# A change to a kernel

A Trainium2 kernel in Tile. Each change is traced through the code before it is run; then its result is given, and at the end why.

## The inputs

From the reference program:

~~~python
kernel_name = 'mk_gnn_preln_d1_gnn_r8_c1a144'
def setup_inputs(seed: int=0):
    np.random.seed(seed)
    _w = jnp.asarray
    def _rec_inputs():
        import jax
        import jax.numpy as jnp
        _gk = jax.random.key(seed)
        x = -0.0005121 + 1.001 * jax.random.normal(jax.random.fold_in(_gk, 1), (12500, 64), jnp.float32)
        _s = jax.random.randint(jax.random.fold_in(_gk, 2), (200000,), 0, 12500, jnp.int32)
        _d = jax.random.randint(jax.random.fold_in(_gk, 3), (200000,), 0, 12500, jnp.int32)
        _loop = jnp.arange(12500, dtype=jnp.int32)
        src = jnp.concatenate([_s, _d, _loop])
        dst = jnp.concatenate([_d, _s, _loop])
        _o = jnp.argsort(dst, stable=True)
        src = src[_o]
        dst = dst[_o]
        edge_attr_32 = -9.77346e-05 + 0.999888 * jax.random.normal(jax.random.fold_in(_gk, 12), (412500, 32), jnp.float32)
        return (x, src, dst, edge_attr_32)
    x, src, dst, edge_attr_32 = _rec_inputs()
    def _L0_gnn_setup():
        import jax, jax.numpy as jnp
        import numpy as np
        N_NODES = 6250
        N_EDGES = 200000
        NODE_DIM = 64
        EDGE_DIM = 32
        UNITS = 64
        def _glorot(key, shape):
            fan_in, fan_out = (shape[0], shape[1])
            lim = jnp.sqrt(6.0 / (fan_in + fan_out))
            return jax.random.uniform(key, shape, jnp.float32, -lim, lim)
        key = jax.random.key(seed)
        ks = jax.random.split(key, 16)
        msg_in = 2 * NODE_DIM + EDGE_DIM
        upd_in = NODE_DIM + UNITS
        return {'node_features': jax.random.normal(ks[0], (N_NODES, NODE_DIM), jnp.float32), 'edge_features': jax.random.normal(ks[1], (N_EDGES, EDGE_DIM), jnp.float32), 'senders': jax.random.randint(ks[2], (N_EDGES,), 0, N_NODES, jnp.int32), 'receivers': jnp.sort(jax.random.randint(ks[3], (N_EDGES,), 0, N_NODES, jnp.int32)), 'W1': _glorot(ks[4], (msg_in, UNITS)), 'b1': jnp.zeros((UNITS,), jnp.float32), 'W2': _glorot(ks[5], (UNITS, UNITS)), 'b2': jnp.zeros((UNITS,), jnp.float32), 'Wa1': _glorot(ks[6], (msg_in, UNITS)), 'ba1': jnp.zeros((UNITS,), jnp.float32), 'Wa2': _glorot(ks[7], (UNITS, 1)), 'ba2': jnp.zeros((1,), jnp.float32), 'Wu1': _glorot(ks[8], (upd_in, UNITS)), 'bu1': jnp.zeros((UNITS,), jnp.float32), 'Wu2': _glorot(ks[9], (UNITS, UNITS)), 'bu2': jnp.zeros((UNITS,), jnp.float32)}
    _L0_gnn_all = _L0_gnn_setup()
    _L0_gnn_in = {k: v for k, v in _L0_gnn_all.items() if k in ('W1', 'b1', 'W2', 'b2', 'Wa1', 'ba1', 'Wa2', 'ba2', 'Wu1', 'bu1', 'Wu2', 'bu2')}
    del _L0_gnn_all
    return {'x': x, 'src': src, 'dst': dst, 'edge_attr_32': edge_attr_32, 'L0_gnn_W1': _L0_gnn_in['W1'], 'L0_gnn_b1': _L0_gnn_in['b1'], 'L0_gnn_W2': _L0_gnn_in['W2'], 'L0_gnn_b2': _L0_gnn_in['b2'], 'L0_gnn_Wa1': _L0_gnn_in['Wa1'], 'L0_gnn_ba1': _L0_gnn_in['ba1'], 'L0_gnn_Wa2': _L0_gnn_in['Wa2'], 'L0_gnn_ba2': _L0_gnn_in['ba2'], 'L0_gnn_Wu1': _L0_gnn_in['Wu1'], 'L0_gnn_bu1': _L0_gnn_in['bu1'], 'L0_gnn_Wu2': _L0_gnn_in['Wu2'], 'L0_gnn_bu2': _L0_gnn_in['bu2']}
~~~

## The kernel

This version passes the check below. Parts that the changes do not touch are left out, as marked.

~~~python
from contextlib import ExitStack
import concourse.bass as bass
import concourse.tile as tile
from concourse import bass_isa, mybir
from concourse._compat import with_exitstack
from concourse.masks import make_identity
F32 = mybir.dt.float32
I32 = mybir.dt.int32
AF = mybir.ActivationFunctionType
ALU = mybir.AluOpType
AX = mybir.AxisListType
ENG = mybir.EngineType
PSUM = bass.MemoryType.PSUM
DRAM = bass.MemoryType.DRAM
P = 128
EP = 128
D = 64
DE = 32
U = 64
C = 2 * U
S1 = U + 1
K = 8
G = 16
R = 32
SHIFT = 8
W = R + SHIFT
WR = 64
H = K // 2
E2 = H * EP
B = 4
ACTS = 6
WINS = 3
NQ = 4
NC = 8
TABLES = 4
RAW = 4
STEP = 24
WARM = 3
ROUND = 12582912.0
WIDE = 128
EPS = 1e-5
NEG = -3.0e38
BIG = 3.0e38
PARTS = [("pair", 4 * C), ("we", C), ("bias", C), ("wu2h", 2 * D), ("wa2", U), ("bu2", D), ("w2b", U), ("wu1a", U), ("wu2", D), ("ba2", 1), ("w_bup", 2 * U), ("bu1", 1)]
HALVED = 3
WHY = "a receiver's number; windows past the last node are padded"
@with_exitstack
def gnn_kernel(ctx: ExitStack, tc: tile.TileContext, n_edges, x, src, dst, dst_row, first, edge,
               weights, out):
    nc = tc.nc
    NB = x.shape[0] // P
    T = src.shape[1]
    NG = T // K
    NP = NB * P
    CB = 14 if NB % 14 == 0 else 2
    full = n_edges // EP
    const = ctx.enter_context(tc.tile_pool(name="const", bufs=1))
    dram = ctx.enter_context(tc.tile_pool(name="dram", bufs=1, space=DRAM))
    ts_d = dram.tile([NP, C], F32, name="ts_d")
    tr_d = dram.tile([NP + WR, C], F32, name="tr_d")
    bu_d = dram.tile([U, NB, P], F32, name="bu_d")
    NT = -(-NB // NC)
    bq_d = dram.tile([NT, P, P // 2 * NC], F32, name="bq_d")
    xb_d = dram.tile([NT, P, NC * D], F32, name="xb_d")
    ident = const.tile([P, P], F32, name="ident")
    make_identity(nc, ident)
    w_all = const.tile([P, sum(n for _, n in PARTS)], F32, name="w_all")
    part, at = {}, 0
# ... lines 69 to 78 left out
    src_full = const.tile([P, T], I32, name="src_sb")
    src_sb = src_full[:EP]
    base_sb = const.tile([1, NG + 1], I32, name="base_sb")
    iota_w = const.tile([P, 2, W], F32, name="iota_w")
    nc.gpsimd.iota(iota_w, pattern=[[-SHIFT, 2], [1, W]], base=0, channel_multiplier=0,
                   allow_small_or_imprecise_dtypes=True)
    iota_p = const.tile([P, 1], F32, name="iota_p")
# ... lines 86 to 88 left out
    real = const.tile([EP, K], F32, name="real")
# ... lines 90 to 92 left out
    unreal = const.tile([EP, K], F32, name="unreal")
    nc.vector.tensor_scalar(unreal, real, 1.0, BIG, op0=ALU.subtract, op1=ALU.mult)
    zero = const.tile([P, P], F32, name="zero")
    nc.vector.memset(zero, 0.0)
    ones = const.tile([P, P], F32, name="ones")
    nc.vector.memset(ones, 1.0)
    starts = list(range(0, NG - 11, B)) + [NG - 11, NG - 9] + list(range(NG - 7, NG))
    NS = len(starts)
    nmax = const.tile([P, NS + 1], F32, name="nmax")
    nc.vector.memset(nmax[:, 0:1], BIG)
    total = const.tile([P, 1], F32, name="total")
    nc.vector.memset(total, 0.0)
    start = const.tile([P, 2], F32, name="start")
    nc.vector.memset(start[:, 0:1], 0.0)
    nc.vector.memset(start[:, 1:2], BIG)
    bases = const.tile([33, NG + 1], I32, name="bases")
    nc.vector.memset(bases[0:1, NG:], 0)
    nc.vector.memset(bases[32:33, NG:], 0)
    acts = [const.tile([EP, K, S1], F32, name=f"acts{i}") for i in range(ACTS)]
    for a in acts:
        nc.vector.memset(a[:, :, U:S1], 1.0)
    wins = [const.tile([P, 2, 2, C], F32, name=f"wins{i}") for i in range(WINS)]
    for w in wins:
        nc.vector.memset(w, 0.0)
    stack = const.tile([2 * D, C], F32, name="stack")
    w2t = const.tile([U, S1], F32, name="w2t")
    w2u = const.tile([S1, 2, U], F32, name="w2u")
    dloc = const.tile([EP, T], F32, name="dloc")
    bj = const.tile([P, NG, 2], F32, name="bj")
    hT = const.tile([2 * D, NB // 2, P], F32, name="hT")
    far = const.tile([EP, 3], F32, name="far")
    wrong = const.tile([EP, 1], I32, name="wrong")
    gather = ctx.enter_context(tc.tile_pool(name="gather", bufs=6))
    with tc.tile_pool(name="node1", bufs=1) as node1, \
            tc.tile_pool(name="node", bufs=2) as node, \
            tc.tile_pool(name="node_ps", bufs=2, space=PSUM) as node_ps:
        x_v = x.rearrange("(p b) d -> p b d", b=NB)
        nc.sync.dma_start(src_full[:, :RAW * K], src[:, :RAW * K])
        raws = [gather.tile([P, K, C], F32, name="gs").rearrange("p k c -> p (k c)").rearrange(
# ... lines 132 to 140 left out
        for c, n in chunks:
            xc = node.tile([P, CB, D], F32, name="xc", bufs=min(len(chunks), 8))[:, :n, :]
# ... lines 143 to 149 left out
        dst_full = node1.tile([P, T], I32, name="dst_sb")
        nc.sync.dma_start(dst_full, dst)
        dst_sb = dst_full[:EP]
        base_full = node1.tile([P, NG], I32, name="base_p")
# ... lines 154 to 156 left out
        pin = tc.keep_in_program_order
        def windows():
# ... lines 159 to 171 left out
            fall = node1.tile([EP, NG - 1], F32, name="fall")
            pin(nc.vector.tensor_tensor(fall, base_p[:, :NG - 1], base_p[:, 1:], ALU.subtract))
            pin(nc.vector.tensor_reduce(far[:, 2:3], fall, AX.X, ALU.max))
        eps = node1.tile([P, 1], F32, name="eps")
        nc.vector.memset(eps, EPS)
        pin(nc.scalar.activation(node1.tile([P, 1], F32, name="spare"), eps, AF.Sqrt))
        xms, sqs, rstds, hs, tss = ({} for _ in range(5))
        def squares(i):
            subtract(i)
            square(i)
        def subtract(i):
            n = chunks[i][1]
            total = node.tile([P, CB], F32, name="total")[:, :n]
            pin(nc.vector.tensor_reduce(total, xcs[i], AX.X, ALU.add))
            xm = xms[i] = xcs[i]
            pin(nc.vector.scalar_tensor_tensor(xm, total[:, :, None].to_broadcast([P, n, D]), -1.0 / D,
                                               xcs[i], op0=ALU.mult, op1=ALU.add))
        def square(i):
            n = chunks[i][1]
            sq = sqs[i] = node.tile([P, CB, D], F32, name="sq", bufs=3)[:, :n, :]
            pin(nc.scalar.activation(sq, xms[i], AF.Square))
        def totals(i):
            n = chunks[i][1]
            rstd = rstds[i] = node.tile([P, CB], F32, name="rstd")[:, :n]
            pin(nc.vector.tensor_reduce(rstd, sqs.pop(i), AX.X, ALU.add))
        def deviation(i):
            pin(nc.scalar.activation(rstds[i], rstds[i], AF.Sqrt, bias=eps, scale=1.0 / D))
        def normal(i):
            n = chunks[i][1]
            rstd = rstds.pop(i)
            pin(nc.vector.reciprocal(rstd, rstd))
            h = hs[i] = node.tile([P, CB, D], F32, name="h")[:, :n, :]
            pin(nc.vector.scalar_tensor_tensor(h, xms.pop(i), 0.0,
                                               rstd[:, :, None].to_broadcast([P, n, D]),
                                               op0=ALU.max, op1=ALU.mult))
        def transpose(i):
            c, nn = chunks[i]
            h = hs.pop(i)
            pts = []
            for b in range(0, nn, 8):
                n = min(8, nn - b)
                pt = node_ps.tile([P, 4, P], F32, name="pt")
                for k in range(n // 2):
                    pin(nc.tensor.transpose(pt[:, k, :], h[:, b + 2 * k:b + 2 * k + 2, :], ident))
                q = (c + b) // 2
                pin(nc.scalar.copy(hT[:, q:q + n // 2, :], pt[:, :n // 2, :]))
        def rows_of(pn, r, c, m):
            for k in range(m // 2):
                for h in range(2):
                    rows = slice(h * D, (h + 1) * D)
                    pin(nc.tensor.matmul(pn[:, h, k, :], hT[rows, c // 2 + k, :],
                                         w_pair[rows, r, h * C:(h + 1) * C], start=True, stop=True))
        def senders(i, first, last):
            c, nn = chunks[i]
            last = min(last, nn)
            if first == 0:
                tss[i] = node.tile([P, CB, C], F32, name="ts")[:, :nn, :]
            ts = tss[i]
            for b in range(first, last, 8):
                m = min(8, last - b)
                pn = node_ps.tile([P, 2, 4, C], F32, name="pn", bufs=3)
# ... lines 233 to 237 left out
        def products():
            w2t_ps = node_ps.tile([P, 4, P], F32, name="pt")[:U, 0, :S1]
            pin(nc.tensor.transpose(w2t_ps, w2b, ident[:S1, :S1]))
            pin(nc.scalar.copy(w2t, w2t_ps))
            w2u_ps = node_ps.tile([P, 4, P], F32, name="pt")[:S1, 0, :U]
            pin(nc.tensor.matmul(w2u_ps, w2t, wu1a, start=True, stop=True))
            pin(nc.scalar.copy(w2u, w2u_ps[:, None, :].to_broadcast([S1, 2, U])))
            for w in wins:
                for r in range(2):
                    rows = slice(WR + r * DE, WR + (r + 1) * DE)
                    pin(nc.scalar.copy(w[rows, :, r, :], we[rows, None, :].to_broadcast([DE, 2, C])))
        RD = 2 * K
        raw_sum, raw_dev = ([node1.tile([P, RD], F32, name=f"{k}{a}") for a in range(RAW // 2)]
# ... lines 251 to 253 left out
        def raw_center(a):
            pin(nc.vector.tensor_reduce(raw_sum[a], flats[a], AX.X, ALU.add))
            pin(nc.vector.scalar_tensor_tensor(flats[a], raw_sum[a][:, :, None].to_broadcast([P, RD, D]), -1.0 / D,
                                               flats[a], op0=ALU.mult, op1=ALU.add))
            sq = raw_sq[a] = node_ps.tile([P, 2, 4, C], F32, name="pn", bufs=3).rearrange(
                "p h k c -> p (h k c)").rearrange("p (r d) -> p r d", d=D)
            pin(nc.scalar.activation(sq, flats[a], AF.Square))
        def raw_total(a):
            pin(nc.vector.tensor_reduce(raw_dev[a], raw_sq.pop(a), AX.X, ALU.add))
            pin(nc.scalar.activation(raw_dev[a], raw_dev[a], AF.Sqrt, bias=eps, scale=1.0 / D))
        def raw_normal(a):
            pin(nc.vector.reciprocal(raw_dev[a], raw_dev[a]))
            pin(nc.vector.scalar_tensor_tensor(flats[a], flats[a], 0.0, raw_dev[a][:, :, None].to_broadcast([P, RD, D]),
                                               op0=ALU.max, op1=ALU.mult))
        def raw_turn(a):
            for r in range(2):
                pt = node_ps.tile([P, 4, P], F32, name="pt")
                for k in range(4):
                    pin(nc.tensor.transpose(pt[:, k, :], raws[a][:, r, 2 * k:2 * k + 2, :], ident))
                pin(nc.scalar.copy(raws[a][:, r, :, :], pt))
# ... lines 274 to 304 left out
        for c, nn in chunks:
            if c in raw_work:
                raw_work[c]()
            tr = node.tile([P, CB, C], F32, name="tr")[:, :nn, :]
            for b in range(0, nn, 8):
                n = min(8, nn - b)
                pn = node_ps.tile([P, 2, 4, C], F32, name="pn", bufs=3)
# ... lines 312 to 323 left out
def tile_bias(tc, c, first, v, work, ps, bus):
    nc = tc.nc
    pin = tc.keep_in_program_order
    m = min(NC, v["NB"] - c)
    if first:
        bus[c] = work.tile([U, P * NC], F32, name="bu", bufs=1)[:, :P * m]
    elif m <= 4:
        return
    i = 0 if first else 4
    n = min(4, m - i)
    pb = ps.tile([P, 4, P], F32, name="mt")[:, :n // 2, :]
    pin(nc.tensor.matmul(pb, v["w_bup"], v["hT"][:, (c + i) // 2:(c + i + n) // 2, :], start=True, stop=True))
    to = bus[c].rearrange("u (h p b) -> u h p b", h=2, b=m)
    for b in range(i, i + n):
        r = b % 2
        if b >= i + 2 and m // 2 > 1:
            continue
        q = 2 if m // 2 > 1 else 1
        rows = slice(r * U, (r + 1) * U)
        pin(nc.vector.tensor_scalar(
            to[:, :, :, b:b + 2 * q - 1:2],
            pb[rows, (b - i) // 2:(b - i) // 2 + q, :].rearrange("u q (h p) -> u h p q", h=2),
            v["bu1"][rows], None, op0=ALU.add))
def tile_bias_out(tc, c, v, bus):
    m = min(NC, v["NB"] - c)
    for h in range(2):
        tc.nc.sync.dma_start(v["bq_d"][c // NC, h * U:(h + 1) * U, :P // 2 * m],
                             bus[c][:, h * P // 2 * m:(h + 1) * P // 2 * m])
def halves(ap, c, n, h, NB):
    return ap.rearrange("(h p b) d -> h p b d", h=2, b=NB)[h, :, c:c + n, :].rearrange("p (k i) d -> p k (i d)", k=2)
def tile_rest(tc, c, step, v, work, rest):
    nc = tc.nc
    n = min(NC, v["NB"] - c)
    if step == 0:
        xt = rest[c] = work.tile([P, 4 * P], F32, name="xt", bufs=1)[:, :n * D]
        for h in range(2):
            nc.sync.dma_start(xt[:, h * n // 2 * D:(h + 1) * n // 2 * D], halves(v["x"], c, n, h, v["NB"]))
    elif step == 1:
        xv = rest[c].rearrange("p (b d) -> p b d", d=D)
        tc.keep_in_program_order(
            nc.vector.tensor_tensor(xv, xv, v["bu2_r"][:, None, :].to_broadcast([P, n, D]), ALU.add))
    else:
        nc.sync.dma_start(v["xb_d"][c // NC, :, :n * D], rest.pop(c))
def one_pass(tc, n_edges, v):
    nc = tc.nc
    NB, T, NG, NP, NT = (v[k] for k in ("NB", "T", "NG", "NP", "NT"))
# ... lines 370 to 374 left out
    wa2, ba2_c, w2b, wu1a, wu2h, we, gather = (
        v[k] for k in ("wa2", "ba2_c", "w2b", "wu1a", "wu2h", "we", "gather"))
    AHEAD = 2
    starts, NS, nmax, total, start, ones, bases, acts, wins, stack, w2u = (
        v[k] for k in ("starts", "NS", "nmax", "total", "start", "ones", "bases", "acts", "wins",
                       "stack", "w2u"))
    batch = [sum(1 for i in starts if i <= g) - 1 for g in range(NG)]
    size = [e - i for i, e in zip(starts, starts[1:] + [NG])]
    pin = tc.keep_in_program_order
    with ExitStack() as ctx:
        keep = ctx.enter_context(tc.tile_pool(name="keep", bufs=1))
        NH = NP // 2
        sums = keep.tile([P, NH + 2 * W], F32, name="sums")
        stand = keep.tile([P, NH + 2 * W], F32, name="stand")
        base_lo, base_hi = bases[0:1], bases[32:33]
        scale = keep.tile([P, NS], F32, name="scale")
        inv = keep.tile([P, 1], F32, name="inv")
        eos = [keep.tile([P, NQ * H * P], F32, name=f"eo{i}") for i in range(2)]
        dbs = keep.tile([P, NQ * H * P], F32, name="dbs")
        hT = v["hT"].rearrange("d b p -> d (b p)")
        with tc.tile_pool(name="work2", bufs=2) as work2, \
                tc.tile_pool(name="small", bufs=3) as small, \
                tc.tile_pool(name="pre_ps", bufs=AHEAD + 1, space=PSUM) as pre_ps, \
                tc.tile_pool(name="one_ps", bufs=1, space=PSUM) as one_ps:
            pes, gss, lgs, ps_, psums, sps, pps, ees, mts, sms = ({} for _ in range(10))
            at_sp, at_lo, at_hi, bus, rest = {}, {}, {}, {}, {}
            tr_w = bass.AP(tensor=tr_d.tensor, offset=tr_d.offset,
                           ap=[[C, NP + WR - SHIFT], [SHIFT * C, 2], [1, C]])
            def registers(g, engine, at, base=base_sb, top=NP - 1):
                n = min(NQ, NG + (base is not base_sb) - g)
                _, regs = nc.values_load_multi_w_load_instructions(
                    base[0:1, g:g + n], engines=[engine], min_val=0, max_val=top,
                    skip_runtime_bounds_check_because=WHY)
                for i in range(n):
                    at[g + i] = regs[i]
            def load(g):
                t = g * K
                if g % NQ == 0:
                    registers(g, ENG.SP, at_sp)
                full = None if g < RAW else gather.tile([P, K, C], F32, name="gs")
                gss[g] = full
                for j in range(0 if g < RAW else K):
                    rows = WIDE if j == 3 else EP
                    nc.gpsimd.indirect_dma_start(
                        out=full[:rows, j, :], out_offset=None, in_=ts_d[:, :],
                        in_offset=bass.IndirectOffsetOnAxis(ap=src_full[:rows, t + j:t + j + 1], axis=0))
                if g % NQ == 0:
                    n = min(NQ, NG - g) * E2
                    eo = eos[g // NQ % 2]
                    i = g // NQ % 2
                    db = dbs[i * WR:(i + 1) * WR].bitcast(I32)
                    for i in range(g, min(g + NQ, NG)):
                        e = slice((i - g) * E2, (i - g + 1) * E2)
                        ees[i] = eo[:, e], db[:, e]
                    nc.sync.dma_start(eo[WR:, :n],
                                      edge[:, g * E2:g * E2 + n])
                    for r in range(2):
                        nc.sync.dma_start(
                            db[r * R:(r + 1) * R, :n],
                            bass.AP(tensor=dst_row.tensor, offset=dst_row[r:r + 1, g * E2:].offset,
                                    ap=[[0, R], [1, n]]))
                eo, db = ees.pop(g)
                win = wins[g % WINS]
                for r in range(2):
                    nc.sync.dma_start(win[r * R:(r + 1) * R, :, r, :],
                                      tr_w[bass.ds(at_sp[g], R), :, :])
                for h in range(2):
                    e = slice(h * E2 // 2, (h + 1) * E2 // 2)
                    pin(nc.vector.tensor_scalar(eo[:WR, e], db[:, e], bj[g // NQ % 2 * WR:(g // NQ % 2 + 1) * WR, g, h:h + 1], None,
                                                op0=ALU.is_equal))
                pe = pes[g] = pre_ps.tile([P, K, C], F32, name="pe")[:EP]
                for q in range(H):
                    pin(nc.tensor.matmul(pe[:, 2 * q:2 * q + 2, :], eo[:, q * EP:(q + 1) * EP],
                                         win[:, q // 2, :, :], start=True,
                                         stop=g >= RAW))
                    if g < RAW:
                        turned = v["raws"][g // 2][:, g % 2].rearrange("p k d -> p (k d)")
                        pin(nc.tensor.matmul(pe[:, 2 * q:2 * q + 2, :], turned[:, q * EP:(q + 1) * EP],
                                             v["w_pair"][:, 0], start=False, stop=True))
            def begin(g):
                gs = gss.pop(g)
                sm = sms[g] = work2.tile([EP, K, C], F32, name="sm", bufs=2)
                if g < RAW:
                    pin(nc.vector.tensor_copy(sm, pes[g]))
                else:
                    pin(nc.vector.tensor_tensor(sm, pes[g], gs, ALU.add))
                pin(nc.scalar.activation(pes[g], sm, AF.Tanh))
            def end(g, then=None):
                s = batch[g]
                if g == starts[s]:
                    lgs[s] = small.tile([EP, B * K], F32, name="lg")
                gs, th = sms.pop(g), pes.pop(g)
                def message():
                    pin(nc.vector.scalar_tensor_tensor(acts[g % ACTS][:, :, 0:U], th[:, :, U:C], 1.0,
                                                       gs[:, :, U:C], op0=ALU.add, op1=ALU.mult))
                if g < NG - 1:
                    message()
                att = th[:, :, 0:U]
                pin(nc.vector.scalar_tensor_tensor(att, th[:, :, 0:U], 1.0, gs[:, :, 0:U],
                                                   op0=ALU.add, op1=ALU.mult))
                pin(nc.vector.tensor_tensor(att, att, wa2[:EP, None, :].to_broadcast([EP, K, U]),
                                            ALU.mult))
                k = (g - starts[s]) * K
                pin(nc.vector.tensor_reduce(lgs[s][:, k:k + K], att, AX.X, ALU.add))
                if then:
                    then()
                if g == starts[s] + size[s] - 1:
                    mts[s] = top(s)
                if g == NG - 1:
                    message()
            def top(s):
                n = size[s] * K
                lg = lgs[s]
                pin(nc.vector.tensor_tensor(lg[:, :n], lg[:, :n], ba2_c[:EP].to_broadcast([EP, n]), ALU.add))
                if s == NS - 1:
                    pin(nc.vector.tensor_tensor(lg[:, n - K:n], lg[:, n - K:n], real, ALU.mult))
                    pin(nc.vector.tensor_tensor(lg[:, n - K:n], lg[:, n - K:n], unreal, ALU.add))
                mx = small.tile([EP, 1], F32, name="mx")
                pin(nc.vector.tensor_reduce(mx, lg[:, :n], AX.X, ALU.max))
                mt = one_ps.tile([P, 4, P], F32, name="mt")[:, 0, :EP]
                pin(nc.tensor.transpose(mt, mx.to_broadcast([EP, P]), ident[:EP, :EP]))
                return mt
            def weigh(s):
                n = size[s] * K
                gm = small.tile([P, 1], F32, name="gm")
                pin(nc.vector.tensor_reduce(gm, mts.pop(s), AX.X, ALU.max, negate=True))
                pin(nc.vector.tensor_tensor(nmax[:, s + 1:s + 2], gm, nmax[:, s:s + 1], ALU.min))
                fall = small.tile([P, 1], F32, name="fall")
                pin(nc.vector.tensor_tensor(fall, nmax[:, s + 1:s + 2], nmax[:, s:s + 1], ALU.subtract))
                pin(nc.scalar.activation(scale[:, s:s + 1], fall, AF.Exp))
                p = ps_[s] = small.tile([EP, B * K], F32, name="p")
                psum = small.tile([EP, 1], F32, name="psum")
                pin(nc.scalar.activation(p[:, :n], lgs.pop(s)[:, :n], AF.Exp, bias=nmax[:EP, s + 1:s + 2],
                                         accum_out=psum))
                psums[s] = psum
            bank = one_ps.tile([P, 4, P], F32, name="sp").rearrange("p k c -> p (k c)")
# ... lines 511 to 513 left out
            def by_node(g):
                k = (g - starts[batch[g]]) * K
                wt = work2.tile([EP, K, W], F32, name="wt")
                p = ps_[batch[g]]
                pin(nc.vector.tensor_tensor(
                    same.rearrange("p (r h) w -> p r h w", r=2), iota_ps[:, :, None, :].to_broadcast([EP, 2, H, W]),
                    dloc[:, g * K:(g + 1) * K].rearrange("p (r h) -> p r h", r=2)[:, :, :, None].to_broadcast(
                        [EP, 2, H, W]), ALU.is_equal))
                pin(nc.vector.tensor_tensor(wt, same, p[:, k:k + K, None].to_broadcast([EP, K, W]), ALU.mult))
                sp = sps[g] = bank[:S1, :W]
                for j in range(K):
                    pin(nc.tensor.matmul(sp, acts[g % ACTS][:, j, :], wt[:, j, :],
                                         start=j == 0, stop=j == K - 1))
            def out_of(g):
                sp = sps[g]
                ss = sps[g] = work2.tile([S1, W], F32, name="ss")
                pin(nc.vector.tensor_copy(ss, sp))
            def project(g):
                pp = pps[g] = one_ps.tile([P, 4, P], F32, name="mt")[:, 0, :W]
                pin(nc.tensor.matmul(pp, w2u.rearrange("s h u -> s (h u)"), sps.pop(g),
                                     start=True, stop=True))
            def put(g, part=None):
                if g % NQ == 0 and g not in at_lo:
                    registers(g, ENG.DVE, at_lo, base_lo, NH + W)
                    registers(g, ENG.DVE, at_hi, base_hi, NH + W)
                s = batch[g]
                for h, at in enumerate((at_lo, at_hi)):
                    rows, cols = slice(h * U, (h + 1) * U), bass.ds(at[g], W)
                    if part != "stand":
                        pp = pps[g]
                        if g == starts[s]:
                            pin(nc.vector.scalar_tensor_tensor(sums[rows, cols], sums[rows, cols],
                                                               scale[rows, s:s + 1], pp[rows],
                                                               op0=ALU.mult, op1=ALU.add))
                        else:
                            pin(nc.vector.tensor_tensor(sums[rows, cols], sums[rows, cols], pp[rows],
                                                        ALU.add))
                    if part != "sums":
                        pin(nc.vector.tensor_copy(stand[rows, cols],
                                                  nmax[rows, s + 1:s + 2].to_broadcast([U, W])))
            assert NB % 2 == 0 and NT <= 13
            bs, xs, spare = {}, {}, {}
            def width(t):
                return min(NC, NB - t * NC)
            def inputs(t):
                n = P // 2 * NC
                if t < 8:
                    i = (t // 4 + (NG - 1) // NQ + 1) % 2
                    bs[t], xs[t] = eos[i][:, t % 4 * n:(t % 4 + 1) * n], hT[:, t * n:(t + 1) * n]
                else:
                    gs = gather.tile([P, K, C], F32, name="gs").rearrange("p k c -> p (k c)")
                    bs[t], xs[t] = gs[:, :n], gs[:, n:]
                m = width(t)
                bs[t], xs[t] = bs[t][:, :P // 2 * m], xs[t][:, :m * D]
                nc.sync.dma_start(bs[t], bq_d[t, :, :P // 2 * m])
                nc.sync.dma_start(xs[t], xb_d[t, :, :m * D])
            at, weighed = [None, None], [0]
            def weigh_upto(s):
                while weighed[0] <= s:
                    weigh(weighed[0])
                    weighed[0] += 1
            def totals(s):
                pin(nc.vector.scalar_tensor_tensor(total[:EP], total[:EP], scale[:EP, s:s + 1], psums.pop(s),
                                                   op0=ALU.mult, op1=ALU.add))
            def sum_up(g):
                one, two = at
                if one is not None:
                    out_of(one)
                yield
                if two is not None:
                    put(two)
                yield
                if one is not None:
                    project(one)
                if g is not None:
                    s = batch[g]
                    weigh_upto(s)
                    if g == starts[s]:
                        totals(s)
                    by_node(g)
                at[:] = g, one
                yield
            for g in range(AHEAD):
                load(g)
            done = 0
            for g in range(NG):
                more = None
                if done <= g - B - 1 or g >= NG - 14 and done < g - 3 or g >= NG - 8 and done < g - 2 or \
                        g >= NG - 6 and done < g - 1 or g >= NG - 4 and done < g:
                    more, done = sum_up(done), done + 1
                if more and g == NG - 1:
                    next(more)
                begin(g)
                if more and g < NG - 1:
                    next(more)
                if g < 4:
# ... lines 610 to 619 left out
                if 0 <= t < NT and r in (1, 5):
                    tile_bias(tc, t * NC, r == 1, v, work2, one_ps, bus)
# ... lines 622 to 625 left out
                end(g)
                if batch[g] and g == starts[batch[g]]:
                    weigh_upto(batch[g] - 1)
                if g in (NG - 15, NG - 9, NG - 7, NG - 5):
                    for _ in sum_up(done):
                        pass
                    done += 1
                    if g == starts[batch[g]] + size[batch[g]] - 1:
                        weigh_upto(batch[g])
                for t in {NG - 5: [0, 1], NG - 4: [2, 3], NG - 2: range(4, NT)}.get(g, []):
                    inputs(t)
                if g == min(30, NG):
                    pin(nc.vector.tensor_reduce(far[:, 0:1], dloc, AX.X, ALU.max))
                    pin(nc.vector.tensor_scalar(far[:, 0:1], far[:, 0:1], -float(R - 1), None,
                                                op0=ALU.add))
                if g == min(40, NG):
                    pin(nc.vector.tensor_reduce(far[:, 1:2], dloc, AX.X, ALU.min, negate=True))
                if g == min(46, NG):
                    worst = small.tile([EP, 1], F32, name="worst", bufs=1)
                    pin(nc.vector.tensor_reduce(worst, far, AX.X, ALU.max))
                    worst_ps = one_ps.tile([P, 4, P], F32, name="mt")[:EP, 0, :EP]
                    pin(nc.tensor.transpose(worst_ps, worst.to_broadcast([EP, EP]), ident[:EP, :EP]))
                if g == min(47, NG):
                    pin(nc.vector.tensor_reduce(worst, worst_ps, AX.X, ALU.max))
                    pin(nc.vector.tensor_scalar(wrong, worst, 0.0, None, op0=ALU.is_gt))
                if 0 <= t < NT:
                    if r == 7:
                        tile_bias_out(tc, t * NC, v, bus)
                    elif r in (0, 3, 6):
                        tile_rest(tc, t * NC, r // 3, v, work2, rest)
            tc.mark_branch_hint_location("again", "LikelyTaken",
                                         engines=[ENG.SP, ENG.DVE, ENG.PE, ENG.Activation])
            def factors():
                fac = stand[:, W:W + NH]
                pin(nc.scalar.activation(fac, fac, AF.Exp, bias=last, scale=-1.0))
            two, one = at[1], at[0]
            end(NG - 1, then=lambda: put(two))
            out_of(one)
            weigh_upto(NS - 1)
            totals(NS - 1)
            project(one)
# ... lines 667 to 672 left out
            free = [work2.tile([P, K, C], F32, name="sm", bufs=2).rearrange("p k c -> p (k c)") for _ in range(2)]
            free.append(hT[:, 8 * P // 2 * NC:8 * P // 2 * NC + K * C])
            uts, outs = ([f[:, i * P // 2 * NC:(i + 1) * P // 2 * NC] for f in free] for i in range(2))
            free_ps = [pre_ps.tile([P, K, C], F32, name="pe").rearrange("p k c -> p (k c)") for _ in range(3)]
            sv, fv = (t[:, W:W + NH].rearrange("f (p b) -> f p b", b=NB) for t in (sums, stand))
            pos = {}
            def first(t):
                n = width(t)
                ut, at = uts[t % 3][:, :P // 2 * n], slice(t * NC, t * NC + n)
                pin(nc.vector.scalar_tensor_tensor(ut.rearrange("u (p b) -> u p b", b=n), sv[:, :, at], inv,
                                                   fv[:, :, at], op0=ALU.mult, op1=ALU.mult))
                pin(nc.gpsimd.tensor_tensor(ut, ut, bs.pop(t), ALU.add))
            def silu(t):
                ut = uts[t % 3][:, :P // 2 * width(t)]
                pin(nc.scalar.activation(ut, ut, AF.Silu))
            def second(t):
                n = width(t) // 2
                uv = uts[t % 3][:, :P * n].rearrange("u (m i) -> u i m", i=n)
                po = pos[t] = free_ps[t % 3][:, :H * 2 * D].rearrange("p (i h d) -> p i h d", h=2, d=D)[:, :n]
                for i in range(n):
                    pin(nc.tensor.matmul(po[:, i, :, :], uv[:, i], wu2h, start=True, stop=True))
            def rest(t):
                n = width(t)
                res = outs[t % 3][:, :n * D]
                rv, xv = (a.rearrange("p (h i d) -> p i h d", h=2, d=D) for a in (res, xs.pop(t)))
                pin(nc.vector.tensor_tensor(rv, pos.pop(t), xv, ALU.add))
                for h in range(2):
                    nc.sync.dma_start(halves(v["out"], t * NC, n, h, NB), res[:, h * n // 2 * D:(h + 1) * n // 2 * D])
            all_ps = one_ps.tile([P, 4, P], F32, name="mt")[:, 0, :]
            pin(nc.tensor.matmul(all_ps[:, 0:1], ones, total, start=True, stop=True))
# ... lines 703 to 707 left out
            put(NG - 1, "sums")
            for t in range(NT + 2):
                if t < NT:
                    first(t)
                if 1 <= t <= NT:
                    silu(t - 1)
                    second(t - 1)
# ... lines 715 to 718 left out
def general(tc, n_edges, v, dst):
    nc = tc.nc
    NB, T, NG, NP, CB, full = (v[k] for k in ("NB", "T", "NG", "NP", "CB", "full"))
# ... lines 722 to 725 left out
    with ExitStack() as ctx:
        keep = ctx.enter_context(tc.tile_pool(name="keep_g", bufs=1))
        act_d = dram.tile([EP, T, S1], F32, name="act_d")
        sum_d = [dram.tile([NP + P, S1], F32, name=f"sum_d{r}") for r in range(TABLES)]
        before = keep.tile([EP, EP], F32, name="before")
        nc.vector.memset(before, 1.0)
        nc.gpsimd.affine_select(before, before, pattern=[[-1, EP]], compare_op=ALU.is_gt, fill=0.0,
                                base=0, channel_multiplier=1)
        spare = keep.tile([EP, 1], F32, name="spare")
        nc.gpsimd.iota(spare, pattern=[[0, 1]], base=NP, channel_multiplier=1,
                       allow_small_or_imprecise_dtypes=True)
        dst_sb = keep.tile([EP, T], I32, name="dst_g")
        nc.sync.dma_start(dst_sb, dst)
        dstf = keep.tile([EP, T], F32, name="dstf")
        nc.vector.tensor_copy(dstf, dst_sb)
        logit = keep.tile([EP, T], F32, name="logit")
        zero = keep.tile([P, 9 * S1], F32, name="zero_g")
# ... lines 743 to 749 left out
        with tc.tile_pool(name="bu_g", bufs=2) as work:
            for t in range(v["NT"]):
                m = min(NC, NB - t * NC)
                raw = work.tile([U, 2, P // 2 * NC], F32, name="raw_g")
                for h in range(2):
                    nc.sync.dma_start(raw[:, h, :P // 2 * m], v["bq_d"][t, h * U:(h + 1) * U, :P // 2 * m])
                bu = work.tile([U, NC, P], F32, name="bu_g")[:, :m, :]
# ... lines 757 to 760 left out
        with tc.tile_pool(name="gather_g", bufs=2) as gather, \
                tc.tile_pool(name="edge_g", bufs=2) as work, \
                tc.tile_pool(name="edge_g_ps", bufs=2, space=PSUM) as edge_ps:
            for g in range(0, T, G):
                ng = min(G, T - g)
                et = work.tile([DE, 2, G // 2 * EP], F32, name="et")
# ... lines 767 to 769 left out
                act = work.tile([EP, G, S1], F32, name="act")
                nc.vector.memset(act[:, :, U:S1], 1.0)
                for k in range(0, ng, K):
                    gs = gather.tile([EP, K, C], F32, name="gs_g")
                    gd = gather.tile([EP, K, C], F32, name="gd_g")
# ... lines 775 to 780 left out
                    pe = edge_ps.tile([P, K, C], F32, name="pe_g")[:EP]
# ... lines 782 to 788 left out
                    att = work.tile([EP, K, U], F32, name="att_g")
# ... lines 790 to 798 left out
        top = keep.tile([P, 1], F32, name="top")
        nc.vector.memset(top, NEG)
        nc.vector.tensor_reduce(top[:EP], logit, AX.X, ALU.max)
        top_all = keep.tile([P, 1], F32, name="top_all")
# ... lines 803 to 805 left out
        total = keep.tile([P, 1], F32, name="total_g")
        nc.vector.memset(total, 0.0)
        nc.vector.tensor_reduce(total[:EP], logit, AX.X, ALU.add)
        inv = keep.tile([P, 1], F32, name="inv_g")
        nc.gpsimd.partition_all_reduce(inv, total, P, bass_isa.ReduceOp.add)
        nc.vector.reciprocal(inv, inv)
        with tc.tile_pool(name="sums_g", bufs=2) as work, \
                tc.tile_pool(name="sums_g_ps", bufs=2, space=PSUM) as sums_ps:
            for g in range(0, T, G):
                ng = min(G, T - g)
                act = work.tile([EP, G, S1], F32, name="act")
                nc.sync.dma_start(act[:, :ng, :], act_d[:, g:g + ng, :])
                for k in range(0, ng, K):
                    t = g + k
                    mine = dstf[:, t:t + K]
                    row = sums_ps.tile([P, K, P], F32, name="row")[:EP, :, :EP]
# ... lines 822 to 824 left out
                    same = work.tile([EP, K, EP], F32, name="same")
                    nc.vector.tensor_tensor(same, row, mine[:, :, None].to_broadcast([EP, K, EP]), ALU.is_equal)
                    weight = work.tile([EP, K, EP], F32, name="weight")
# ... lines 828 to 830 left out
                    later = work.tile([EP, K], F32, name="later")
                    nc.vector.tensor_reduce(later, same, AX.X, ALU.max)
                    away = work.tile([EP, K], F32, name="away")
                    nc.vector.tensor_scalar(away, mine, -1.0, spare, op0=ALU.mult, op1=ALU.add)
                    nc.vector.tensor_tensor(away, away, later, ALU.mult)
                    to = work.tile([EP, K], I32, name="to")
                    nc.vector.tensor_tensor(to, away, mine, ALU.add)
                    ps = sums_ps.tile([P, K, P], F32, name="ps_g")[:EP]
# ... lines 839 to 841 left out
                    sm = work.tile([EP, K, S1], F32, name="sm")
# ... lines 843 to 851 left out
        with tc.tile_pool(name="upd_g", bufs=2) as work, \
                tc.tile_pool(name="upd_g_ps", bufs=2, space=PSUM) as upd_ps:
            for c in range(0, NB, CB):
                part = work.tile([P, TABLES, CB, S1], F32, name="part")
# ... lines 856 to 859 left out
                xc = work.tile([P, CB, D], F32, name="xc_g")
                nc.sync.dma_start(xc, x_v[:, c:c + CB, :])
                res = work.tile([P, CB, D], F32, name="res_g")
                for b in range(0, CB, 4):
                    n = min(4, CB - b)
                    pa = upd_ps.tile([S1, 4, P], F32, name="pa")
                    for i in range(n):
                        nc.tensor.transpose(pa[:, i, :], part[:, 0, b + i, :], ident)
                    sT = work.tile([S1, 4, P], F32, name="sT")
                    nc.vector.tensor_copy(sT[:, :n, :], pa[:, :n, :])
                    pg = upd_ps.tile([U, 4, P], F32, name="pg")
                    nc.tensor.matmul(pg[:, :n, :], w2b, sT[:, :n, :], start=True, stop=True)
                    aT = work.tile([U, 4, P], F32, name="aT")
                    nc.vector.tensor_scalar(aT[:, :n, :], pg[:, :n, :], inv[:U], None, op0=ALU.mult)
                    pu = upd_ps.tile([U, 4, P], F32, name="pu_g")
                    nc.tensor.matmul(pu[:, :n, :], wu1a, aT[:, :n, :], start=True, stop=True)
                    uT = work.tile([U, 4, P], F32, name="uT_g")
                    bb = work.tile([U, 4, P], F32, name="bb_g")
# ... lines 878 to 880 left out
                    po = upd_ps.tile([P, 4, D], F32, name="po_g")
# ... lines 882 to 887 left out
_WEIGHTS = ["W1", "b1", "W2", "b2", "Wa1", "ba1", "Wa2", "ba2", "Wu1", "bu1", "Wu2", "bu2"]
def _laid_out(w):
    import numpy as np
    first = np.concatenate([w["Wa1"], w["W1"]], axis=1)
    part = {k: np.zeros((P, n), np.float32) for k, n in PARTS}
    for r in range(2):
        for h in range(2):
            at = (2 * r + h) * C
            part["pair"][h * D:(h + 1) * D, at:at + C] = first[r * D:(r + 1) * D]
    for r in (0, 64, 96):
        part["we"][r:r + DE] = first[2 * D:]
    part["bias"][:] = np.concatenate([w["ba1"], w["b1"]])
    for h in range(2):
        part["wu2h"][h * U:(h + 1) * U, h * D:(h + 1) * D] = w["Wu2"]
    part["wa2"][:] = w["Wa2"].reshape(-1)
    part["bu2"][:] = w["bu2"]
    part["ba2"][:] = w["ba2"]
    for r in range(2):
        part["w_bup"][r * D:(r + 1) * D, r * U:(r + 1) * U] = w["Wu1"][:D]
    part["bu1"][:, 0] = np.tile(w["bu1"], 2)
    part["w2b"][:S1] = np.concatenate([w["W2"], w["b2"][None]])
    part["wu1a"][:U] = w["Wu1"][D:]
    part["wu2"][:U] = w["Wu2"]
    return np.concatenate([part[k] for k, _ in PARTS], axis=1)
def kernel(x, src, dst, edge_attr_32, **weights):
    import numpy as np
    import concourse.bacc as bacc
    from concourse.bass_utils import run_bass_kernel_spmd
    x, src, dst, edge = (np.asarray(a) for a in (x, src, dst, edge_attr_32))
# ... lines 917 to 919 left out
    def padded(a, rows, mode="constant"):
        return np.pad(a, [(0, rows - a.shape[0])] + [(0, 0)] * (a.ndim - 1), mode=mode)
# ... lines 922 to 933 left out
    nc = bacc.Bacc("TRN2", target_bir_lowering=False, num_devices=1)
    args = [nc.dram_tensor(k, v.shape, mybir.dt.from_np(v.dtype), kind="ExternalInput").ap()
            for k, v in arrays.items()]
    out = nc.dram_tensor("out_0_dram", (nb * P, D), F32, kind="ExternalOutput").ap()
# ... lines 938 to 942 left out
~~~

## The check

Each version is built for the chip and then run in the instruction-level simulator with its race detector on. The run must end, and the outputs must be finite and agree with the reference within bounds. A version can fail by a data race, a semaphore race, a deadlock, NaN or inf, wrong values, a read of memory that it has not written, or a refusal by the build. The simulator fills memory that was never written with NaN and refuses most reads of bytes that still belong to an earlier tile. Tile gives a tile its slot at its first write; tiles of one tag take their slots in the order in which the code first writes them, while other ready work may be reordered; a deadlock over slots is found when the kernel is built.

## Change 1, to the kernel above

~~~diff
--- before.py
+++ after.py
@@ -37,6 +37,7 @@
 STEP = 24
 WARM = 3
 ROUND = 12582912.0
+RING = 8192
 WIDE = 128
 EPS = 1e-5
 NEG = -3.0e38
@@ -397,6 +398,7 @@
                 tc.tile_pool(name="pre_ps", bufs=AHEAD + 1, space=PSUM) as pre_ps, \
                 tc.tile_pool(name="one_ps", bufs=1, space=PSUM) as one_ps:
             pes, gss, lgs, ps_, psums, sps, pps, ees, mts, sms = ({} for _ in range(10))
+            ths = {}
             at_sp, at_lo, at_hi, bus, rest = {}, {}, {}, {}, {}
             tr_w = bass.AP(tensor=tr_d.tensor, offset=tr_d.offset,
                            ap=[[C, NP + WR - SHIFT], [SHIFT * C, 2], [1, C]])
@@ -453,17 +455,19 @@
                                              v["w_pair"][:, 0], start=False, stop=True))
             def begin(g):
                 gs = gss.pop(g)
-                sm = sms[g] = work2.tile([EP, K, C], F32, name="sm", bufs=2)
+                sm = sms[g] = work2.tile([EP, K, C], F32, name="sm", bufs=3)
                 if g < RAW:
                     pin(nc.vector.tensor_copy(sm, pes[g]))
                 else:
                     pin(nc.vector.tensor_tensor(sm, pes[g], gs, ALU.add))
-                pin(nc.scalar.activation(pes[g], sm, AF.Tanh))
+                th = ths[g] = work2.tile([EP, K, C], F32, name="th", bufs=2)
+                pin(nc.scalar.activation(th, sm, AF.Tanh))
             def end(g, then=None):
                 s = batch[g]
                 if g == starts[s]:
                     lgs[s] = small.tile([EP, B * K], F32, name="lg")
-                gs, th = sms.pop(g), pes.pop(g)
+                gs, th = sms.pop(g), ths.pop(g)
+                pes.pop(g)
                 def message():
                     pin(nc.vector.scalar_tensor_tensor(acts[g % ACTS][:, :, 0:U], th[:, :, U:C], 1.0,
                                                        gs[:, :, U:C], op0=ALU.add, op1=ALU.mult))
@@ -567,6 +571,7 @@
                 bs[t], xs[t] = bs[t][:, :P // 2 * m], xs[t][:, :m * D]
                 nc.sync.dma_start(bs[t], bq_d[t, :, :P // 2 * m])
                 nc.sync.dma_start(xs[t], xb_d[t, :, :m * D])
+            LAST = NG - 17
             at, weighed = [None, None], [0]
             def weigh_upto(s):
                 while weighed[0] <= s:
@@ -598,7 +603,7 @@
             done = 0
             for g in range(NG):
                 more = None
-                if done <= g - B - 1 or g >= NG - 14 and done < g - 3 or g >= NG - 8 and done < g - 2 or \
+                if done <= g - B - 2 or g >= NG - 14 and done < g - 3 or g >= NG - 8 and done < g - 2 or \
                         g >= NG - 6 and done < g - 1 or g >= NG - 4 and done < g:
                     more, done = sum_up(done), done + 1
                 if more and g == NG - 1:
@@ -617,19 +622,21 @@
                 if g + AHEAD < NG:
                     load(g + AHEAD)
                 t, r = divmod(g - 16, STEP)
-                if 0 <= t < NT and r in (1, 5):
-                    tile_bias(tc, t * NC, r == 1, v, work2, one_ps, bus)
+                if 0 <= t < NT and r in (2, 6):
+                    tile_bias(tc, t * NC, r == 2, v, work2, one_ps, bus)
                 if more:
                     next(more)
                 if g == NG - 1:
                     break
-                end(g)
-                if batch[g] and g == starts[batch[g]]:
-                    weigh_upto(batch[g] - 1)
+                for e in ([g - 1] if 0 < g < LAST else []) + ([g - 1, g] if g == LAST else []) + ([g] if g > LAST else []):
+                    end(e)
+                    if batch[e] and e == starts[batch[e]]:
+                        weigh_upto(batch[e] - 1)
                 if g in (NG - 15, NG - 9, NG - 7, NG - 5):
-                    for _ in sum_up(done):
-                        pass
-                    done += 1
+                    for _ in range(2 if g == NG - 15 else 1):
+                        for _ in sum_up(done):
+                            pass
+                        done += 1
                     if g == starts[batch[g]] + size[batch[g]] - 1:
                         weigh_upto(batch[g])
                 for t in {NG - 5: [0, 1], NG - 4: [2, 3], NG - 2: range(4, NT)}.get(g, []):
@@ -670,7 +677,7 @@
             factors()
             by_node(NG - 1)
             put(one, "sums")
-            free = [work2.tile([P, K, C], F32, name="sm", bufs=2).rearrange("p k c -> p (k c)") for _ in range(2)]
+            free = [work2.tile([P, K, C], F32, name="sm", bufs=3).rearrange("p k c -> p (k c)") for _ in range(2)]
             free.append(hT[:, 8 * P // 2 * NC:8 * P // 2 * NC + K * C])
             uts, outs = ([f[:, i * P // 2 * NC:(i + 1) * P // 2 * NC] for f in free] for i in range(2))
             free_ps = [pre_ps.tile([P, K, C], F32, name="pe").rearrange("p k c -> p (k c)") for _ in range(3)]
@@ -931,7 +938,8 @@
     }
     arrays["weights"] = _laid_out({w: np.asarray(weights[f"L0_gnn_{w}"]) for w in _WEIGHTS})
     arrays = {f"in_{k}_dram": v for k, v in arrays.items()}
-    nc = bacc.Bacc("TRN2", target_bir_lowering=False, num_devices=1)
+    nc = bacc.Bacc("TRN2", target_bir_lowering=False, num_devices=1,
+                   dynamic_dma_scratch_size=RING)
     args = [nc.dram_tensor(k, v.shape, mybir.dt.from_np(v.dtype), kind="ExternalInput").ap()
             for k, v in arrays.items()]
     out = nc.dram_tensor("out_0_dram", (nb * P, D), F32, kind="ExternalOutput").ap()
~~~

### Trace

1. The diff, in order.
- `RING = 8192`, handed to `Bacc` as `dynamic_dma_scratch_size`: the SWDGE descriptor area in SBUF.
- `ths = {}` is added; tag `sm` goes from 2 to 3 slots of 4096 B; new tag `th` in `work2` has 2 slots of 4096 B. Tanh writes `th` instead of `pes[g]`.
- `end` reads `ths.pop(g)` and drops `pes[g]`.
- `LAST = NG - 17`; the steady summing lag goes from `g - B - 1` to `g - B - 2`.
- `tile_bias` runs at r 2 and 6 instead of 1 and 5 (PSUM tag `mt`, one slot).
- `end` runs for g-1 below LAST, for both at LAST, for g above. At NG-15 two extra `sum_up` run instead of one.
- The tail's `free` tiles take tag `sm` with bufs 3.

2. Numbers. 412500 edges over 128 give 3223 columns, padded to a multiple of K: T = 3224, NG = 403. NB = 98, NP = 12544, NH = 6272, NT = 13. `starts` is 0,4,...,388, then 392, 394, 396..402, so NS = 107. LAST = 386 and NG-15 = 388.

3. Does SBUF still fit? Bytes per partition from the printed tiles:
- `const`: ident 512, w_all 1346*4 = 5384, src 12896, base_sb and bases 3232, iota_w 320, zero and ones 1024, nmax 448, acts 12480, wins 6144, stack, w2t and w2u 1312, dloc 12896, bj 3224, hT 25088, small columns about 216. Total about 85176.
- gather 6*4096 = 24576, making 109752.
- keep: sums and stand 50816, scale and inv about 460, eos 16384, dbs 8192, making about 185604.
- work2: sm 12288, th 8192, bu 4096, xt 2048, wt 2560, ss 320 = 29504, making 215108. small adds about 1184: 216292.

The Trainium skill gives 224 KiB active less a 16 KiB descriptor carveout: about 208 KiB. That would be exceeded, but with 8192 reserved the room is about 216 KiB, leaving about 4,700. Before the change the total was 204004. The lines defining `same` and `iota_ps` are left out; even a 1280 B `same` in SBUF would fit. No overflow follows.

4. Is an 8 KiB ring too small for a gather? Each `indirect_dma_start` moves at most 128 rows of 512 B. Descriptors are 16 B, so 8192 B hold 512 per partition line, while one gather spreads about 8 rows plus a completion over each of 16 engines. The skill warns of hangs when a pattern needs more descriptors than the carveout holds; these gathers are far below. Whether smaller rings add waits affects time only, as far as the printed lines show.

5. PSUM space: `pe` is 4 KiB, two banks, times 3 = 6; `mt` and `sp` are one each; 8 in all, unchanged. `pe` of g is now last read by the add or copy in `begin(g)`. `load(g+2)` reuses the slot of g-1, whose reader ran in the previous trip. Closed.

6. Do `sm` and `th` slots cycle? At `begin(g)`, `sm` uses the slot of g-3; `end(g-2)` ran in trip g-1, so only g-1 and g are live. `th` of g takes the slot of g-2, whose readers are in `end(g-2)`, also in trip g-1. Trip 0 runs no `end`; trip 1 runs `end(0)`, whose `ths[0]` was stored in trip 0. Trip 386 runs `end(385)` and `end(386)`; trip 387 runs `end(387)`. Trip 402 breaks, then `end(NG - 1, ...)` runs. Each group ends once, after its `begin`.

7. Operands: Tanh goes SBUF to SBUF on ScalarE. The DVE ops in `end` read `th` and `gs`, both starting at partition 0, so the skill's hang for inputs in different quadrants does not apply. `att` writes `th[:, :, 0:U]`, while `message` reads `th[:, :, U:C]`, disjoint. `gs` there is `sms.pop(g)`, fully written.

8. Can `acts` (6 buffers) be overwritten too early? Trip g runs `by_node(g-6)`, then `end(g-1)` writes slot (g-1)%6. Slot d%6 is rewritten by `end(d+6)` in trip d+7, after `by_node(d)` in trip d+6. With the old lag of 5 and new `end` it would also have been safe. At trip 386, `by_node(380)` reads slot 2 before `end(386)` writes slot 2. At 387, 381 and 387 share slot 3, again read first. At 388, `by_node(382)` precedes `end(388)`, slot 4. Tile draws each WAR edge in this order.

9. Are the weights ready? Batch s ends in `end(4s+3)`, trip 4s+4, where `top(s)` writes `mt`. `end(4s+4)` in trip 4s+5 is followed by `weigh_upto(s)`. `by_node(4s)` comes in trip 4s+6. For batch 96 (384..387): `top` in trip 387, `weigh` after `end(388)` in trip 388, then the two extra sums handle 383 and 384. `ps_[96]` exists for 384.

10. Single-slot `mt`: does a cycle form? Writer order around a batch: `project` in trip 4s+4; `top(s)` at its end; `project` in trip 4s+5; next `project` in 4s+6. Readers: `put` in 4s+5 frees the first; `weigh(s)` at the end of 4s+5 frees `top`; `put` in 4s+6 reads the next. Between `top` and `weigh`, PE waits at `project`, with `by_node` matmuls behind it. DVE must reach `weigh(s)` through `end(4s+4)`, which needs only `sm` and `th` of 4s+4. `begin(4s+5)` needs `pe` loaded in trip 4s+3. So DVE advances and PE is released.

11. `tile_bias` in the new order: its DVE read sits right after its matmul. In trips with g mod 4 = 1 that read would stand ahead of `weigh(s)` while its `mt` waits for it. Trips 18, 22, 42, 46 have g mod 4 = 2, after `weigh(s)`. The middle `next(more)` must lie among the left-out lines before `load`, since the printed calls make only two of three; `put` then frees the slot first.
`bu` (one slot) is filled at r 2 and 6 and stored at r 7, still in that order; last t = 12 is stored at trip 311.

12. `worst_ps` at trip 46: written after `project(39)`, freed by the reduce at trip 47. `project` in 47 waits for that reduce; DVE before it runs `by_node` elementwise work and `end(46)`, none needing that project. `end(47)`, with its `top`, is in trip 48. No cycle.

13. Tail: trip 388 formerly left done = 385 with one extra sum; now sums 382, 383, 384 also leave 385, `at` = [384, 383]. Trip 389 satisfies `done < g - 3` (385 < 386) and onward matches the former schedule. `lg`, `p` and `psum` hold at most two live batches against three slots in the steady loop.
`free` takes two of three `sm` slots after groups 400 and 401 are finished; `free_ps` waits only for the `begin` reads.

14. Forecast. No printed line breaks an order or a slot. The riskiest accesses are `acts[g % ACTS]` at LAST, closed by `by_node` before `end(386)`, and the `mt` order, closed by the move to r 2 and 6. The narrowest quantity is SBUF, with about 4.7 KB left thanks to `RING`. A pass is expected, with left-out allocations the residual doubt.

Verdict before the run: it passes the check (chance of passing: 82 in 100).

### Result

The version deadlocked.

~~~text
DeadlockException: Deadlock detected!
Tile mt_29046 (needed by I-29047, InstMatmult from kernel.py::537) is waiting for a slot of tag 'mt' (without tag= or offset=, a tile's tag is its name) of pool 'one_ps' (bufs=1); all of that tag's slots are held by mt_28982.
Tile gs_29412 (needed by I-29415, InstDMACopy from kernel.py::420) is waiting for a slot of tag 'gs' (without tag= or offset=, a tile's tag is its name) of pool 'gather' (bufs=6); all of that tag's slots are held by gs_28928, gs_29012, gs_29122, gs_29210, gs_29274, gs_29340.
If the tiles on a line above must be live at the same time, raise bufs= for their tag or give some of them another tag.
  line 946, in kernel: with tile.TileContext(nc) as tc:
~~~

## Trying a fix

The matmul at 537 is in `project`; by order and id spacing this is trip 388. `mt_28982` is then `top(96)` from `end(387)`, and `mt_29046` is `project(381)`. Only `weigh(96)` frees that slot, pinned on DVE after `end(388)`. There `message` overwrites `acts[4]`, still needed by the matmuls of `by_node(382)`, which are pinned on PE behind `project(381)`: a cycle. The stalled `begin` calls keep the six `gs` tiles, so that line is a consequence. The lag `g - B - 2` sets it off: formerly 382 was summed in trip 387. A repair must either free `mt` before that overwrite or supply a seventh `acts` buffer. Calling `weigh_upto` before `end(e)` needs no SBUF, and covers every batch start in the loop.

~~~diff
--- before.py
+++ after.py
@@ -630,7 +630,7 @@
                     break
                 for e in ([g - 1] if 0 < g < LAST else []) + ([g - 1, g] if g == LAST else []) + ([g] if g > LAST else []):
-                    end(e)
                     if batch[e] and e == starts[batch[e]]:
                         weigh_upto(batch[e] - 1)
+                    end(e)
                 if g in (NG - 15, NG - 9, NG - 7, NG - 5):
                     for _ in range(2 if g == NG - 15 else 1):
~~~

`weigh(96)` now needs only the transpose of trip 387, whose slot `put(380)` frees earlier in trip 388. PE then runs `project(381)` and `by_node(382)`, and `end(388)` may overwrite `acts[4]`. The two extra sums find their inputs in order. At the single-group batches the move frees `mt` before the next `top`. No space is added. Left-out lines and a fault in the tail that the deadlock hid are the remaining doubt, so a pass is likely. Chance of passing: 82 in 100.

The patched version passed the check.

The run confirms that calling `weigh_upto` first breaks the cycle; the patched version was not run on a chip. The patch cures the fault and keeps the whole change. It gives up an overlap: at a batch start `end(e)` no longer runs on DVE ahead of the wait for `top`. "A repair must either free `mt` before that overwrite or supply a seventh `acts` buffer" is too narrow: summing 382 a trip earlier would also serve.

## Why change 1 failed

The deciding rule comes from the code and the message: `pin` fixes each engine's order, a one-slot tag makes its next writer wait for the last reader, and a write into a reused buffer waits for the old reader. Before the change the sum of group g-6 ran in trip g-1, so its matmuls stood a trip ahead of the `end(g)` that reuses the buffer.

On a chip. The build stops while the instructions are being ordered, so no program exists and nothing reaches a chip.

On a chip. The build stops while the instructions are being ordered, so no program exists and nothing reaches a chip.

The trace in hindsight. Step 8 missed it. It listed the exact pair, "At 388, `by_node(382)` precedes `end(388)`, slot 4", and closed on trace order. That order excludes a race, but makes DVE wait for PE. What PE waited for at that point was not checked.

Step 10 held the other half. It said `end(4s+4)` "needs only `sm` and `th`", which omits the `acts` buffer it writes. In the steady loop the conclusion still stands: the old reader, `by_node(4s-2)`, is in trip 4s+4, ahead of the blocked projection of trip 4s+5. After LAST, `end(388)` comes in trip 388 itself, so reader and writer share the blocked trip. Step 10 was not redone for those trips, although step 9 had them, and step 14 closed the `acts` access for `end(386)` alone. Step 14 was also wrong that no printed line breaks an order or a slot, and that the move to r 2 and 6 closed the `mt` order: that move settles only where `tile_bias` stands.

To carry over. When a pipeline changes its lag, redo the wait cycle of each one-slot tag for the steady trips and for the trips at and after the switch, counting an overwrite of a reused buffer as a wait for its old reader on the other engine. A reader traced before the overwrite can still sit behind the blocked instruction.
